# Order of TensorE work in one step of the edge phase: segment scans, reciprocal counts and the edge MLP

A Trainium2 kernel in raw Bass, reviewed for correctness before it was run.

## The reference

~~~python
import numpy as np
import jax
import jax.numpy as jnp
def _softmax(x, axis=-1):
    return jax.nn.softmax(x, axis=axis)
def _gelu(x):
    return jax.nn.gelu(x, approximate=True)
def _silu(x):
    return jax.nn.silu(x)
def _sigmoid(x):
    return jax.nn.sigmoid(x)
def _layernorm(x, axis=-1, eps=1e-05):
    m = jnp.mean(x, axis=axis, keepdims=True)
    v = jnp.var(x, axis=axis, keepdims=True)
    return (x - m) / jnp.sqrt(v + eps)
def _scatter_add(tgt, idx, src, axis=0):
    return tgt.at[idx].add(src)
def _segment_sum(src, seg, n):
    return jax.ops.segment_sum(src, seg, n)
kernel_name = 'mk_gnn_preln_d2_gnn_r64_64d637'
def setup_inputs(seed: int=0):
    np.random.seed(seed)
    _w = jnp.asarray
    def _rec_inputs():
        import jax
        import jax.numpy as jnp
        _gk = jax.random.key(seed)
        x = -0.0005121 + 1.001 * jax.random.normal(jax.random.fold_in(_gk, 1), (100000, 64), jnp.float32)
        src = jax.random.randint(jax.random.fold_in(_gk, 2), (50000,), 0, 100000, jnp.int32)
        dst = jax.random.randint(jax.random.fold_in(_gk, 3), (50000,), 0, 100000, jnp.int32)
        _o = jnp.argsort(dst, stable=True)
        src = src[_o]
        dst = dst[_o]
        edge_attr_32 = -5.16925e-05 + 1.00005 * jax.random.normal(jax.random.fold_in(_gk, 13), (50000, 32), jnp.float32)
        edge_weight = jax.random.uniform(jax.random.fold_in(_gk, 15), (50000,), jnp.float32, 0.0, 0.999999)
        return (x, src, dst, edge_attr_32, edge_weight)
    x, src, dst, edge_attr_32, edge_weight = _rec_inputs()
    def _L0_gnn_setup():
        import jax, jax.numpy as jnp
        import numpy as np
        N_NODES = 50000
        N_EDGES = 12500
        D_IN = 64
        D_OUT = 64
        key = jax.random.key(seed)
        k_feat, k_src, k_dst, k_ew, k_wn, k_bn, k_ws = jax.random.split(key, 7)
        feat = jax.random.normal(k_feat, (N_NODES, D_IN), dtype=jnp.float32)
        src = jax.random.randint(k_src, (N_EDGES,), 0, N_NODES, dtype=jnp.int64)
        dst = jax.random.randint(k_dst, (N_EDGES,), 0, N_NODES, dtype=jnp.int64)
        edge_weight = jax.random.uniform(k_ew, (N_EDGES,), dtype=jnp.float32)
        W_neigh = jax.random.normal(k_wn, (D_IN, D_OUT), dtype=jnp.float32) / np.sqrt(D_IN)
        b_neigh = jax.random.normal(k_bn, (D_OUT,), dtype=jnp.float32) * 0.01
        W_self = jax.random.normal(k_ws, (D_OUT, D_IN), dtype=jnp.float32) / np.sqrt(D_IN)
        return {'feat': feat, 'src': src, 'dst': dst, 'edge_weight': edge_weight, 'W_neigh': W_neigh, 'b_neigh': b_neigh, 'W_self': W_self}
    _L0_gnn_all = _L0_gnn_setup()
    _L0_gnn_in = {k: v for k, v in _L0_gnn_all.items() if k in ('W_neigh', 'b_neigh', 'W_self')}
    del _L0_gnn_all
    def _L1_gnn_setup():
        import jax, jax.numpy as jnp
        import numpy as np
        N_NODES = 100000
        N_EDGES = 50000
        EDGE_OUT = 32
        HID = 128
        NODE_OUT = 64
        N_GRAPHS = 16
        key = jax.random.key(seed)
        ks = jax.random.split(key, 9)
        x = jax.random.normal(ks[0], (N_NODES, 64), dtype=jnp.float32)
        edge_index = jax.random.randint(ks[1], (2, N_EDGES), 0, N_NODES, dtype=jnp.int64)
        edge_attr = jax.random.normal(ks[2], (N_EDGES, EDGE_OUT), dtype=jnp.float32)
        u = jax.random.normal(ks[3], (N_GRAPHS, 1), dtype=jnp.float32)
        batch = jnp.sort(jax.random.randint(ks[4], (N_NODES,), 0, N_GRAPHS, dtype=jnp.int64))
        d_in = 3 * EDGE_OUT + 1
        W1 = jax.random.normal(ks[5], (d_in, HID), dtype=jnp.float32) / np.sqrt(d_in)
        b1 = jnp.zeros((HID,), dtype=jnp.float32)
        W2 = jax.random.normal(ks[6], (HID, NODE_OUT), dtype=jnp.float32) / np.sqrt(HID)
        b2 = jnp.zeros((NODE_OUT,), dtype=jnp.float32)
        return {'x': x, 'edge_index': edge_index, 'edge_attr': edge_attr, 'u': u, 'batch': batch, 'W1': W1, 'b1': b1, 'W2': W2, 'b2': b2}
    _L1_gnn_all = _L1_gnn_setup()
    _L1_gnn_in = {k: v for k, v in _L1_gnn_all.items() if k in ('u', 'W1', 'b1', 'W2', 'b2')}
    del _L1_gnn_all
    return {'x': x, 'src': src, 'dst': dst, 'edge_attr_32': edge_attr_32, 'edge_weight': edge_weight, 'L0_gnn_W_neigh': _L0_gnn_in['W_neigh'], 'L0_gnn_b_neigh': _L0_gnn_in['b_neigh'], 'L0_gnn_W_self': _L0_gnn_in['W_self'], 'L1_gnn_u': _L1_gnn_in['u'], 'L1_gnn_W1': _L1_gnn_in['W1'], 'L1_gnn_b1': _L1_gnn_in['b1'], 'L1_gnn_W2': _L1_gnn_in['W2'], 'L1_gnn_b2': _L1_gnn_in['b2']}
def reference(x, src, dst, edge_attr_32, edge_weight, L0_gnn_W_neigh, L0_gnn_b_neigh, L0_gnn_W_self, L1_gnn_u, L1_gnn_W1, L1_gnn_b1, L1_gnn_W2, L1_gnn_b2):
    import jax
    import jax.numpy as jnp
    def _L0_gnn_ref(feat, src, dst, edge_weight, W_neigh, b_neigh, W_self):
        import jax, jax.numpy as jnp
        import numpy as np
        N_NODES = 50000
        N_EDGES = 12500
        D_IN = 64
        D_OUT = 64
        msg = feat[src] * edge_weight[:, None]
        agg = jax.ops.segment_sum(msg, dst, num_segments=feat.shape[0])
        neigh_feat = agg @ W_neigh + b_neigh
        self_feat = feat @ W_self.T
        return neigh_feat + self_feat
    def _L1_gnn_ref(x, edge_index, edge_attr, u, batch, W1, b1, W2, b2):
        import jax, jax.numpy as jnp
        import numpy as np
        N_NODES = 100000
        N_EDGES = 50000
        EDGE_OUT = 32
        HID = 128
        NODE_OUT = 64
        N_GRAPHS = 16
        N = x.shape[0]
        row = edge_index[0]
        seg_sum = jax.ops.segment_sum(edge_attr, row, num_segments=N)
        seg_max = jax.ops.segment_max(edge_attr, row, num_segments=N)
        cnt = jax.ops.segment_sum(jnp.ones((edge_attr.shape[0], 1), edge_attr.dtype), row, num_segments=N)
        seg_mean = seg_sum / jnp.maximum(cnt, 1.0)
        seg_max = jnp.where(cnt > 0, seg_max, 0.0)
        h = jnp.concatenate([seg_sum, seg_max, seg_mean, u[batch]], axis=1)
        h = jax.nn.relu(h @ W1 + b1)
        return h @ W2 + b2
    edge_index = jnp.stack([src, dst])
    batch0 = jnp.zeros((100000,), jnp.int32)
    h = jnp.maximum(_layernorm(x, axis=-1), 0.0)
    x = x + _L0_gnn_ref(h, src, dst, edge_weight, L0_gnn_W_neigh, L0_gnn_b_neigh, L0_gnn_W_self)
    h = jnp.maximum(_layernorm(x, axis=-1), 0.0)
    x = x + _L1_gnn_ref(h, edge_index, edge_attr_32, L1_gnn_u, batch0, L1_gnn_W1, L1_gnn_b1, L1_gnn_W2, L1_gnn_b2)
    return x
_drawn_inputs = setup_inputs
def setup_inputs(seed=0):
    import zlib
    import numpy as np
    out = dict(_drawn_inputs(seed))
    spreads = {'L1_gnn_b1': (0.0, 0.1), 'L1_gnn_b2': (0.0, 0.1)}
    factors = {'L0_gnn_b_neigh': 6.786}
    for name, (base, spread) in spreads.items():
        noise = np.random.default_rng([zlib.crc32(name.encode()), seed]).standard_normal(out[name].shape)
        drawn = base * np.exp(spread * noise) if base else spread * noise
        out[name] = jnp.asarray(drawn.astype(out[name].dtype))
    for name, factor in factors.items():
        out[name] = (out[name] * factor).astype(out[name].dtype)
    return out
~~~

## The kernel before

This version passed the check below.

Parts that the change does not touch are left out, as marked.

~~~python
import math
from contextlib import ExitStack
import concourse.bass as bass
from concourse import mybir
F32 = mybir.dt.float32
BF16 = mybir.dt.bfloat16
F16 = mybir.dt.float16
I32 = mybir.dt.int32
U32 = mybir.dt.uint32
ALU = mybir.AluOpType
ACT = mybir.ActivationFunctionType
AX = mybir.AxisListType.X
P = 128
GT = 8
DIGIT = 32
FLT_MAX = 3.4028234663852886e38
EPS = 1e-5
class Own:
    def __init__(self, sem, paced):
        self.sem, self.paced, self.done, self.n, self.at, self.per = sem, paced, 0, 0, None, 0
    def fold(self):
        self.done += self.n
# ... lines 23 to 42 left out
    def __call__(self, ins):
        value = self.note(ins)
        self.eng.wait_ge(self.sem, value)
        if self.paced is not None and not isinstance(value, int):
            self.eng.sem_inc(self.paced, 1)
def graph_layers(nc, x, src, dst, attr, weight, w_neigh, b_neigh, w_self, u, w1, b1, w2, b2, out):
    N, D = x.shape
    E, DE = attr.shape
    HID = w1.shape[1]
    KU = 3 * DE
    FT = E // P
    TAIL = E - FT * P
    NW = -(-N // P)
    LASTN = N - (NW - 1) * P
    NG = 2 * (-(-(FT + 1) // (2 * GT)))
    NT = NG * GT
    FG = FT // GT
    RT = FT - FG * GT
    RE = DE + 1
    PARTS = 3
    KEY = PARTS * D // 2
    RM = KEY + 1
    LANES = DIGIT * DIGIT
    assert D == 64 and DE == 32 and HID == P and 0 < TAIL < P and NW <= LANES and FG % 2 == 0
    ctx = ExitStack()
    with ctx:
        def sb(name, shape, dt=F32):
            return ctx.enter_context(nc.sbuf_tensor(name, shape, dt))
        def sem(name):
            return ctx.enter_context(nc.semaphore(name))
        def dram(name, shape, dt=F32):
            return nc.dram_tensor(name, shape, dt, kind="Internal").ap()
        ROWS = E + P + 48
# ... lines 76 to 121 left out
        CODES = ("lane", "dst", "node")
# ... lines 123 to 184 left out
        ps = [ctx.enter_context(nc.psum_tensor(f"ps{n}", [P, 512], F32)) for n in range(8)]
# ... lines 186 to 196 left out
        TRIPS = NG // 2
# ... lines 198 to 295 left out
        def rank_act(act, own, r, stage=None):
# ... lines 297 to 300 left out
            def step(g, b, count):
                own.step(g, 2 + (stage is not None))
                act.wait_ge(r["h"], g + 1)
                act.sem_inc(paced["act"], 1)
# ... lines 305 to 314 left out
                act.sem_inc(r["t_used"], 1)
                if stage is not None:
                    if isinstance(g, int) and g == 0:
                        own.skip()
                    else:
# ... lines 320 to 363 left out
        def norm_scale(dve, own, b, count, scale):
            dve.wait_ge(ln["root"], count)
            own(nc.vector.reciprocal(stat[b][:, 2, :], stat[b][:, 3, :]))
            if scale is not None:
                own(nc.vector.tensor_tensor(stat[b][:, 2, :], stat[b][:, 2, :], scale, ALU.mult))
            return nc.vector.scalar_tensor_tensor(h[b][:, :, :], xc[b][:, :, :], 0.0, wide(stat[b][:, 2, :]),
# ... lines 370 to 399 left out
        ATTR_LOADS = FG // 2 + 2
        MG = FG + 1
# ... lines 402 to 407 left out
        with nc.Block() as block:
# ... lines 409 to 564 left out
            def _(pe):
                def tally(g, b, first=False, final=False):
                    pe.wait_ge(hg["oh"], g + 1)
                    for c in range(3):
                        for k in range(GT):
                            last = nc.tensor.matmul(ps[c][0:DIGIT, 0:DIGIT], oh_hi[b][:, c, k, :], oh_lo[b][:, c, k, :],
                                                    start=(first and k == 0), stop=(final and k == GT - 1))
                    last.then_inc(hg["used"], 1)
                pe.wait_ge(made["const"], 1)
# ... lines 574 to 599 left out
        with nc.Block() as block:
# ... lines 601 to 661 left out
            def _(dve):
# ... lines 663 to 669 left out
                def step(g, b, count):
# ... lines 671 to 675 left out
                    dve.sem_inc(msg["x_used"], 1)
                    if isinstance(g, int) and g == 0:
                        for _ in range(3):
                            own.skip()
# ... lines 680 to 731 left out
                own.fold()
                done = own.done
                with act.If(act.value_load(unsorted_i[0:1, 0:1], min_val=0, max_val=1) > 0):
                    rank_act(act, own, r_dst)
                    own.fold()
                with act.Else():
                    act.sem_inc(own.sem, own.done - done)
        with nc.Block() as block:
            @block.gpsimd
            def _(pool):
                own = own_waits(pool, "pool")
                scatter_rows(pool, by_node.rearrange("p t c -> (p t) c"), to_node)
            @block.sync
            def _(sp):
                sp.dma_start(rows[:, 0:FT, :], by_lane[:, 0:FT, :]).then_inc(loaded["lane"], 16)
                sp.dma_start(rows[0:TAIL, FT, :], by_lane[0:TAIL, FT, :]).then_inc(loaded["lane"], 16)
                sp.wait_ge(loaded["lane"], 32)
            @block.vector
            def _(dve):
                own = own_waits(dve, "dve")
                dve.wait_ge(loaded["lane"], 32)
                own(nc.vector.tensor_copy(code_i[:, 0:NT], rows[:, :, DE]))
                own(nc.vector.tensor_scalar(code_i[:, :], code_i[:, :], 7, None, ALU.arith_shift_right))
                digits_of(own, "node", code_i)
                rank_dve(dve, own, r_node, "node", idx_node)
            @block.tensor
            def _(pe):
                rank_pe(pe, r_node)
            @block.scalar
            def _(act):
                own = own_waits(act, "act")
                def stage(g, b, count):
                    act.wait_ge(r_node["idx"], g + 1)
                    act.sem_inc(paced["act"], 1)
                    stage_rows(act, own, idx_node, to_node, g, b, count)
                act.wait_ge(loaded["lane"], 32)
                rank_act(act, own, r_node, stage)
        QT = 4
        QG = -(-(FT + 1) // QT)
        QR = FT - (QG - 1) * QT
        q = {n: sem(f"q_{n}") for n in ("staged", "a_ps", "a_used", "s_used", "flags", "scanned", "run", "cnt_ps", "inv",
                                        "inv_ps", "u", "sums", "h_ps", "hid", "v_ps", "row")}
        v_out = [sem(f"v_out{b}") for b in range(2)]
        assert QG % 2 == 0 and QG * QT + QT <= NT
        c_ps = [ps[4][:, QT * b:QT * b + QT] for b in range(2)]
        def over_edges(eng, step):
            step(0, 0, 1)
            step(1, 1, 1)
            with eng.Fori(0, QG // 2 - 2) as i:
                for b in range(2):
                    step(i * 2 + (2 + b), b, i + 2)
            step(QG - 2, 0, QG // 2)
            step(QG - 1, 1, QG // 2)
        with nc.Block() as block:
            @block.sync
            def _(sp):
                sp.dma_start(rows[:, 0:FT, :], by_node[:, 0:FT, :]).then_inc(loaded["node"], 16)
                sp.dma_start(rows[0:TAIL, FT, :], by_node[0:TAIL, FT, :]).then_inc(loaded["node"], 16)
                sp.wait_ge(made["node_copy"], 1)
                sp.dma_start(near_f[1:P, :], node_f[0:P - 1, :]).then_inc(loaded["shift"], 16)
                sp.dma_start(near_f[0:1, 1:NT], node_f[P - 1:P, 0:NT - 1]).then_inc(loaded["shift"], 16)
                sp.wait_ge(made["sign"], 1)
                sp.dma_start(near_f[0:P - 1, :], node_f[1:P, :]).then_inc(loaded["shift"], 16)
                sp.dma_start(near_f[P - 1:P, 0:NT - 1], node_f[0:1, 1:NT]).then_inc(loaded["shift"], 16)
                def store(g, b):
                    sp.wait_ge(q["row"], g + 1)
                    sp.sem_inc(paced["sp"], 1)
                    sp.dma_start(mlp_row[bass.ds(g * (QT * P), QT * P), :].rearrange("(t p) c -> p t c", p=P),
                                 v_row[b][:, :, :]).then_inc(v_out[b], 16)
                prime(sp, v_out)
                with sp.Fori(0, QG // 2 - 1) as i:
                    for b in range(2):
                        store(i * 2 + b, b)
                store(QG - 2, 0)
                sp.wait_ge(q["row"], QG)
                sp.dma_start(mlp_row[(QG - 1) * QT * P:FT * P, :].rearrange("(t p) c -> p t c", p=P),
                             v_row[1][:, 0:QR, :]).then_inc(v_out[1], 16)
                sp.dma_start(mlp_row[FT * P:E, :], v_row[1][0:TAIL, QR, :]).then_inc(v_out[1], 16)
                sp.wait_ge(v_out[0], 16 * (QG // 2 + 1))
                sp.wait_ge(v_out[1], 16 * (QG // 2 + 2))
            @block.gpsimd
            def _(pool):
                own = own_waits(pool, "pool")
                def stage(g, b):
                    pool.wait_ge(q["a_used"], g + 1)
                    pool.sem_inc(paced["pool"], 1)
                    nc.gpsimd.tensor_copy(
                        s_st[b][:, :, :], sign_b[:, bass.ds(g * QT, QT)].unsqueeze(2).to_broadcast([P, QT, KU]))
                    own(nc.gpsimd.tensor_copy(
                        a_st[b][:, :, 0:2 * DE].rearrange("p t (n c) -> p t n c", n=2),
                        rows[:, bass.ds(g * QT, QT), 0:DE].unsqueeze(2).to_broadcast([P, QT, 2, DE])))
                    pool.sem_inc(q["staged"], 1)
                pool.wait_ge(made["keys"], 1)
                stage(0, 0)
                with pool.Fori(0, QG // 2) as i:
                    own.loop(i, 2)
                    for b in range(2):
                        stage(i * 2 + (b + 1), 1 - b)
                    own.end(QG // 2)
            @block.vector
            def _(dve):
                own = own_waits(dve, "dve")
                own(nc.vector.memset(near_f[0:1, 0:1], -3.0))
                dve.wait_ge(loaded["node"], 32)
                own(nc.vector.tensor_copy(node_f[:, :], rows[:, :, DE]))
                dve.sem_inc(made["node_copy"], 1)
                for t in (run[1], uT[1]):
                    own(nc.vector.memset(t[:, :], 0.0))
                dve.wait_ge(loaded["shift"], 32)
                own(nc.vector.tensor_tensor(near_f[:, :], near_f[:, :], node_f[:, :], ALU.is_equal))
                own(nc.vector.tensor_scalar(sign_b[:, :], near_f[:, :], 2.0, -1.0, ALU.mult, ALU.add))
                own(nc.vector.memset(near_f[:, :], -3.0))
                dve.sem_inc(made["sign"], 1)
                dve.wait_ge(loaded["shift"], 64)
                own(nc.vector.tensor_tensor(near_f[:, :], near_f[:, :], node_f[:, :], ALU.is_equal))
                own(nc.vector.tensor_scalar(key_v[:, :], node_f[:, :], 1.0, None, ALU.add))
                own(nc.vector.tensor_tensor(near_f[:, :], near_f[:, :], key_v[:, :], ALU.mult))
                own(nc.vector.tensor_tensor(key_v[:, :], node_f[:, :], near_f[:, :], ALU.subtract))
                dve.sem_inc(made["keys"], 1)
                def mean(g, b, g1):
                    dve.wait_ge(q["inv_ps"], g1)
                    own(nc.vector.tensor_tensor(uT[b][2 * DE:KU, :], run[b][0:DE, :], ps[5][0:DE, :], ALU.mult))
                    dve.sem_inc(q["u"], 1)
                def row_value(g, b, g1, count):
                    dve.wait_ge(q["v_ps"], g1)
                    dve.wait_ge(v_out[b], count * 16)
                    nc.vector.tensor_copy(v_row[b][:, :, KEY], key_v[:, bass.ds(g * QT, QT)])
                    return own.note(nc.vector.tensor_tensor(
                        sq[:, 0:QT, :], ps[6 + b][:, 0:QT * D].rearrange("p (k c) -> p k c", c=D),
                        c0b[:, :].unsqueeze(1).to_broadcast([P, QT, D]), ALU.subtract))
                def row_parts(b, valued):
                    dve.wait_ge(own.sem, valued)
                    split(own, v_row[b][:, :, :], sq[:, 0:QT, :], rest[:, 0:QT, :]).then_inc(q["row"], 1)
                def step(g, b, count):
                    own.step(g, 8)
                    first = isinstance(g, int) and g == 0
                    c = 1 - b
                    dve.wait_ge(q["flags"], g + 1)
                    own(nc.vector.tensor_tensor_scan(run[b][:, :], keep[b][:, :], aT[b][:, :], run[c][:, 511:512],
                                                     ALU.mult, ALU.add))
                    dve.sem_inc(q["run"], 1)
                    if first:
                        own.skip()
                    else:
                        mean(g - 1, c, g)
                    maxed = own.note(nc.vector.tensor_tensor_scan(
                        uT[b][DE:2 * DE, :], cut[b][DE:2 * DE, :], aT[b][DE:2 * DE, :], uT[c][DE:2 * DE, 511:512],
                        ALU.min, ALU.max))
                    early = isinstance(g, int) and g < 2
                    if early:
                        own.skip()
                    else:
                        valued = row_value(g - 2, b, g - 1, count - 1)
                    dve.wait_ge(own.sem, maxed)
                    dve.sem_inc(q["scanned"], 1)
                    dve.wait_ge(q["cnt_ps"], g + 1)
                    own(nc.vector.reciprocal(inv[b][:, :], c_ps[b]))
                    dve.sem_inc(q["inv"], 1)
                    if early:
                        for _ in range(3):
                            own.skip()
                    else:
                        row_parts(b, valued)
                own.fold()
                over_edges(dve, step)
                own.steps_end(QG)
                mean(QG - 1, 1, QG)
                for b in range(2):
                    row_parts(b, row_value(QG - 2 + b, b, QG - 1 + b, QG // 2))
            @block.tensor
            def _(pe):
                def transposes(g, b):
                    pe.wait_ge(q["staged"], g + 1)
                    pe.wait_ge(q["s_used"], g + 1)
                    for k in range(QT):
                        nc.tensor.matmul(ps[0][0:KU, P * k:P * k + P], a_st[b][:, k, :], ident[:, :], start=True, stop=True)
                    for k in range(QT):
                        last = nc.tensor.matmul(ps[1][0:KU, P * k:P * k + P], s_st[b][:, k, :], identb[:, :],
                                                start=True, stop=True)
                    last.then_inc(q["a_ps"], 1)
                def hidden(g, b, g1):
                    pe.wait_ge(q["u"], g1)
                    pe.wait_ge(q["sums"], g1)
                    nc.tensor.matmul(ps[2 + b][:, :], w1_sb[:, :], uT[b][:, :], start=True, stop=True).then_inc(q["h_ps"], 1)
                def outer(g, b, g1):
                    pe.wait_ge(q["hid"], g1)
                    for k in range(QT):
                        last = nc.tensor.matmul(ps[6 + b][:, D * k:D * k + D], hid[b][:, P * k:P * k + P], w2_sb[:, :],
                                                start=True, stop=True)
                    last.then_inc(q["v_ps"], 1)
                def step(g, b, count):
                    pe.wait_ge(q["run"], g + 1)
                    for k in range(QT):
                        last = nc.tensor.matmul(c_ps[b][:, k:k + 1], run[b][2 * DE:2 * DE + 1, P * k:P * k + P],
                                                ones[2 * DE:2 * DE + 1, 0:1], start=True, stop=True)
                    last.then_inc(q["cnt_ps"], 1)
                    if not (isinstance(g, int) and g < 2):
                        outer(g - 2, b, g - 1)
                    if not (isinstance(g, int) and g == 0):
                        hidden(g - 1, 1 - b, g)
                    pe.wait_ge(q["inv"], g + 1)
                    for k in range(QT):
                        last = nc.tensor.matmul(ps[5][0:DE, P * k:P * k + P], inv[b][:, k:k + 1].to_broadcast([P, DE]),
                                                ident[:, :], start=True, stop=True)
                    last.then_inc(q["inv_ps"], 1)
                    if not (isinstance(g, int) and g == QG - 1):
                        transposes(g + 2, b)
                transposes(0, 0)
                transposes(1, 1)
                over_edges(pe, step)
                outer(QG - 2, 0, QG - 1)
                hidden(QG - 1, 1, QG)
                outer(QG - 1, 1, QG)
            @block.scalar
            def _(act):
                own = own_waits(act, "act")
                act.sem_inc(q["a_used"], 2)
                act.sem_inc(q["s_used"], 1)
                act.sem_inc(q["scanned"], 2)
                def evacuate(g, b):
                    act.wait_ge(q["a_ps"], g + 1)
                    act.sem_inc(paced["act"], 1)
                    act.wait_ge(q["scanned"], g + 1)
                    act.sem_inc(paced["act"], 1)
                    nc.scalar.activation(aT[b][:, :], ps[0][0:KU, :], ACT.Copy)
                    nc.scalar.activation(keep[b][:, :], ps[1][0:KU, :], ACT.Relu)
                    own(nc.scalar.activation(cut[b][DE:2 * DE, :], ps[1][DE:2 * DE, :], ACT.Copy, scale=FLT_MAX))
                    act.sem_inc(q["flags"], 1)
                    act.sem_inc(q["s_used"], 1)
                    act.sem_inc(q["a_used"], 1)
                def relu(g, b, g1):
                    act.wait_ge(q["h_ps"], g1)
                    act.sem_inc(paced["act"], 1)
                    own(nc.scalar.activation(hid[b][:, :], ps[2 + b][:, :], ACT.Relu, bias=hbias[:, :]))
                    act.sem_inc(q["hid"], 1)
                def sums(g, b):
                    act.wait_ge(q["run"], g + 1)
                    act.sem_inc(paced["act"], 1)
                    own(nc.scalar.activation(uT[b][0:DE, :], run[b][0:DE, :], ACT.Copy))
                    act.sem_inc(q["sums"], 1)
                def step(g, b, count):
                    own.step(g, 3)
                    sums(g, b)
                    if isinstance(g, int) and g == 0:
                        own.skip()
                    else:
                        relu(g - 1, 1 - b, g)
                    if isinstance(g, int) and g == QG - 1:
                        own.skip()
                    else:
                        evacuate(g + 2, b)
                evacuate(0, 0)
                evacuate(1, 1)
                own.fold()
                over_edges(act, step)
                own.steps_end(QG)
                relu(QG - 1, 1, QG)
        RING = 4
        WG = -(-NW // GT)
        WF = (N // P) // GT
        WR = N // P - WF * GT
        MEAN = -(-E * P // N)
        CH = min(P, -(-(MEAN + 4 * math.isqrt(MEAN)) // 32) * 32)
        OWN_CHUNKS = 5
        ACT_CHUNKS = GT - OWN_CHUNKS
        AHEAD = RING - 1
        assert WF == WG - 1 and (WG - 2) % RING == 0
        tables = (message, mlp_row)
        def in_rows(at, shape, dt=F32):
            size = shape[0] * shape[1] * (shape[2] if len(shape) > 2 else 1)
            flat = rows[:, :, :].rearrange("p t c -> p (t c)")[:, at:at + size]
            if dt == BF16:
                flat = flat.bitcast(BF16)
            if len(shape) == 2:
                return flat.rearrange("p (k c) -> p k c", k=shape[0])
            return flat.rearrange("p (n k c) -> p n k c", n=shape[0], k=shape[1])
        XW, MW = GT * D, 2 * GT * RM
        x_in = [in_rows(b * XW, (GT, D)) for b in range(RING)]
        y = [in_rows((RING + b) * XW, (GT, D)) for b in range(RING)]
        chunk = [in_rows(2 * RING * XW + b * MW, (2, GT, RM)) for b in range(RING)]
        parts = [in_rows(2 * RING * XW + b * MW, (2, GT, RM), BF16) for b in range(RING)]
        assert 2 * RING * XW + RING * MW <= NT * RE
        w = {n: sem(f"win_{n}") for n in ("x_short", "rows_used", "biased", "pick0", "pick1", "h", "hT_ps", "hT", "o_ps", "y")}
        x_loaded = [sem(f"win_x_loaded{b}") for b in range(RING)]
        rows_loaded = [sem(f"win_rows_loaded{b}") for b in range(RING)]
        own_loaded = [sem(f"win_own_loaded{b}") for b in range(RING)]
        stored = [sem(f"win_stored{b}") for b in range(RING)]
        def over_windows(eng, step, before=2, after=0):
            for g in range(before):
                step(g, g % RING, g // RING + 1)
            with eng.Fori(0, (WG - before - after) // RING) as i:
                for j in range(before, before + RING):
                    step(i * RING + j, j % RING, i + (j // RING + 1))
            for g in range(WG - after, WG):
                step(g, g % RING, g // RING + 1)
        def nodes_of(table, g):
            return table[bass.ds(g * (GT * P), GT * P), :].rearrange("(k p) c -> p k c", p=P)
        def last_nodes(table):
            return (table[WF * GT * P:(WF * GT + WR) * P, :].rearrange("(k p) c -> p k c", p=P), table[N - N % P:N, :])
        with nc.Block() as block:
            @block.sync
            def _(sp):
                at = [sp.alloc_register(f"at{k}") for k in range(GT)]
                def step(g, b, count):
                    sp.reg_load(at, starts[0:1, 0, bass.ds(g * GT, GT)])
                    sp.wait_ge(ln["centred"], g + (MG + 1 - RING))
                    sp.sem_inc(paced["sp"], 1)
                    sp.wait_ge(w["biased"], g + 1)
                    sp.sem_inc(paced["sp"], 1)
                    if isinstance(g, int) and g == WG - 1:
                        full, short = last_nodes(x)
                        sp.dma_start(x_in[b][0:N % P, WR, :], short).then_inc(w["x_short"], 16)
                        sp.wait_ge(w["x_short"], 16)
                        sp.dma_start(x_in[b][:, 0:WR, :], full).then_inc(x_loaded[b], 16)
                    else:
                        sp.dma_start(x_in[b][:, :, :], nodes_of(x, g)).then_inc(x_loaded[b], 16)
                    sp.wait_ge(w["rows_used"], g + 1)
                    sp.sem_inc(paced["sp"], 1)
                    for k in range(GT):
                        sp.dma_start(chunk[b][0:CH, 0, k, :], message[bass.ds(sp.snap(at[k]), CH), :]).then_inc(rows_loaded[b], 16)
                over_windows(sp, step, 1, 1)
            @block.gpsimd
            def _(pool):
                at = [pool.alloc_register(f"own_at{k}") for k in range(OWN_CHUNKS)]
                pool.sem_inc(w["biased"], RING)
                def load(g, b):
                    k0 = GT - OWN_CHUNKS
                    pool.reg_load(at, starts[0:1, 1, bass.ds(g * GT + k0, OWN_CHUNKS)])
                    pool.wait_ge(w["rows_used"], g + 1)
                    pool.sem_inc(paced["pool"], 1)
                    for k in range(OWN_CHUNKS):
                        pool.dma_start(chunk[b][0:CH, 1, k0 + k, :], mlp_row[bass.ds(pool.snap(at[k]), CH), :]).then_inc(own_loaded[b], 16)
                def step(g, b, count):
                    if not (isinstance(g, int) and g + AHEAD >= WG):
                        load(g + AHEAD, (b + AHEAD) % RING)
                    pool.wait_ge(x_loaded[b], count * 16)
                    pool.sem_inc(paced["pool"], 1)
                    pool.wait_ge(stored[b], count * 16)
                    pool.sem_inc(paced["pool"], 1)
                    nc.gpsimd.tensor_tensor(y[b][:, :, :], x_in[b][:, :, :], biasb[:, :].unsqueeze(1).to_broadcast([P, GT, D]),
                                            ALU.add).then_inc(w["biased"], 1)
                for g in range(AHEAD):
                    load(g, g)
                over_windows(pool, step, 0, 2 + RING)
            @block.vector
            def _(dve):
                own = own_waits(dve, "dve")
                def finish(g, b, g1):
                    dve.wait_ge(w["o_ps"], g1)
                    dve.wait_ge(w["biased"], g1 + RING)
                    nc.vector.tensor_tensor(y[b][:, :, :], y[b][:, :, :], ps[4 + b][:, :].rearrange("p (k c) -> p k c", c=D),
                                            ALU.add).then_inc(w["y"], 1)
                def one_hot(n, c):
                    nc.vector.tensor_tensor(pick[c][0:CH, n, :, :], iota_n[0:CH, :].unsqueeze(1).to_broadcast([CH, GT, P]),
                                            near[c][0:CH, n, :].unsqueeze(2).to_broadcast([CH, GT, P]),
                                            ALU.is_equal).then_inc(w[f"pick{n}"], 1)
                def step(g, b, count):
                    own.step(g, 4)
                    c = b % 2
                    dve.wait_ge(x_loaded[b], count * 16)
                    norm_centre(own, c, x_in[b])
                    dve.wait_ge(rows_loaded[b], count * (16 * (2 * GT - OWN_CHUNKS)))
                    dve.wait_ge(own_loaded[b], count * (16 * OWN_CHUNKS))
                    own(nc.vector.tensor_tensor(
                        near[c][0:CH, :, :], chunk[b][0:CH, :, :, KEY],
                        first_of[0:CH, bass.ds(g * GT, GT)].unsqueeze(1).to_broadcast([CH, 2, GT]), ALU.subtract))
                    one_hot(0, c)
                    norm_sum(dve, c, g + (MG + 1))
                    if not (isinstance(g, int) and g < 2):
                        finish(g - 2, (b - 2) % RING, g - 1)
                    one_hot(1, c)
                    norm_scale(dve, own, c, g + (MG + 1), None).then_inc(w["h"], 1)
                own.fold()
                over_windows(dve, step)
                own.steps_end(WG)
                for g in (WG - 2, WG - 1):
                    finish(g, g % RING, g + 1)
            @block.tensor
            def _(pe):
                pe.sem_inc(w["rows_used"], RING)
                def selves(g, b):
                    pe.wait_ge(w["hT"], g + 1)
                    for k in range(4):
                        last = nc.tensor.matmul(ps[4 + b][:, P * k:P * k + P], hT[b % 2][:, k, :], wsT2[:, :],
                                                start=False, stop=(k == 3))
                    last.then_inc(w["o_ps"], 1)
                def step(g, b, count):
                    for n in range(2):
                        if n == 1 and not (isinstance(g, int) and g == 0):
                            selves(g - 1, (b - 1) % RING)
                        pe.wait_ge(w[f"pick{n}"], g + 1)
                        for k in range(GT):
                            for part in range(PARTS):
                                last = nc.tensor.matmul(
                                    ps[4 + b][:, D * k:D * k + D], pick[b % 2][0:CH, n, k, :], parts[b][0:CH, n, k, D * part:D * part + D],
                                    start=(n == 0 and k == 0 and part == 0), stop=False)
                    last.then_inc(w["rows_used"], 1)
                    pe.wait_ge(w["h"], g + 1)
                    transpose_h(pe, b % 2, w["hT_ps"])
                over_windows(pe, step)
                selves(WG - 1, (WG - 1) % RING)
            @block.scalar
            def _(act):
                prime(act, stored)
                def store(g, b, g1):
                    act.wait_ge(w["y"], g1)
                    act.sem_inc(paced["act"], 1)
                    if isinstance(g, int) and g == WG - 1:
                        full, short = last_nodes(out)
                        act.dma_start(full, y[b][:, 0:WR, :]).then_inc(stored[b], 16)
# ... lines 1142 to 1151 left out
                def step(g, b, count):
                    norm_square(act, b % 2, g + (MG + 1))
                    norm_root(act, b % 2, g + (MG + 1))
                    if not (isinstance(g, int) and g + AHEAD >= WG):
                        load(g + AHEAD, (b + AHEAD) % RING)
                    if not (isinstance(g, int) and g < 2):
                        store(g - 2, (b - 2) % RING, g - 1)
                    act.wait_ge(w["hT_ps"], g + 1)
# ... lines 1160 to 1233 left out
_INS = ['x', 'src', 'dst', 'edge_attr_32', 'edge_weight', 'L0_gnn_W_neigh', 'L0_gnn_b_neigh', 'L0_gnn_W_self',
        'L1_gnn_u', 'L1_gnn_W1', 'L1_gnn_b1', 'L1_gnn_W2', 'L1_gnn_b2']
_OUTS = [((100000, 64), 'float32')]
def kernel(**inputs):
# ... lines 1238 to 1243 left out
    for name in _INS:
        a = _np.ascontiguousarray(inputs[name])
        arrays[f"in_{name}_dram"] = a
        args.append(nc.dram_tensor(f"in_{name}_dram", a.shape, _mybir.dt.from_np(a.dtype), kind="ExternalInput").ap())
    for i, (shape, dtype) in enumerate(_OUTS):
        dt = _mybir.dt.from_np(_np.dtype(dtype))
        args.append(nc.dram_tensor(f"out_{i}_dram", shape, dt, kind="ExternalOutput").ap())
# ... lines 1251 to 1254 left out
~~~

## The change

The edge phase is a software pipeline over 98 groups of 512 edges, in which TensorE transposes staged edges, counts segments, broadcasts reciprocals and runs two MLP layers. The change issues the transposes of group g+2 before TensorE waits for the reciprocal of group g. TensorE then has useful work while VectorE finishes its scan and reciprocal, and ScalarE receives the next transposed group sooner.

~~~diff
--- before.py
+++ after.py
@@ -928,15 +928,15 @@
                     if not (isinstance(g, int) and g < 2):
                         outer(g - 2, b, g - 1)
                     if not (isinstance(g, int) and g == 0):
                         hidden(g - 1, 1 - b, g)
+                    if not (isinstance(g, int) and g == QG - 1):
+                        transposes(g + 2, b)
                     pe.wait_ge(q["inv"], g + 1)
                     for k in range(QT):
                         last = nc.tensor.matmul(ps[5][0:DE, P * k:P * k + P], inv[b][:, k:k + 1].to_broadcast([P, DE]),
                                                 ident[:, :], start=True, stop=True)
                     last.then_inc(q["inv_ps"], 1)
-                    if not (isinstance(g, int) and g == QG - 1):
-                        transposes(g + 2, b)
                 transposes(0, 0)
                 transposes(1, 1)
                 over_edges(pe, step)
                 outer(QG - 2, 0, QG - 1)
~~~

## The check

The check is the build for the chip, then a run in the instruction-level simulator with its race detector on. The run must end, and the outputs must be finite and agree with the reference within bounds. The ways it can end:

A. it passes
B. a data race: two accesses to the same memory (SBUF, PSUM or DRAM) that nothing orders, a PSUM bank conflict among them
C. a semaphore race: a wait that different increments can meet, or an increment or clear that is not ordered with a wait and can change what the wait sees
D. deadlock or hang: instructions wait on each other for ever, whether the build finds the cycle, the simulator stops, or the run times out
E. NaN or inf turns up in an output or on the way
F. wrong values: finite, but they differ from the reference by more than the check allows
G. a read of memory that was never written or still holds another tile's data, or an access out of bounds
H. the build refuses the kernel: no space, an operand or instruction that the hardware rules do not allow, or a check of the builder such as low-precision accumulation
I. the chip stops the program with an error

## The review, before the run

Sizes: E = 50000, FT = 390, TAIL = 80, QT = 4, QG = 98, NT = 400. Steps 0, 1, 96 and 97 are unrolled, and the `Fori` covers 2 to 95. A TensorE step g is now: counts, `outer(g-2)`, `hidden(g-1)`, `transposes(g+2)`, the wait on `inv`, then the broadcast into `ps[5]`.

**Deadlock (largest risk of a reorder).** `transposes(g+2)` waits for `staged` >= g+3 and `s_used` >= g+3.
- `s_used` starts at 1, so g+3 means that `evacuate(g+1)` is done. ScalarE runs it in step g-1.
- `evacuate(g+1)` needs `a_ps` >= g+2, from `transposes(g+1)` in TensorE step g-1. It also needs `scanned` >= g+2; that semaphore starts at 2, so VectorE step g-1 supplies it.
- That VectorE step needs `inv_ps` >= g-1 (TensorE step g-2) and `v_ps` >= g-2 (`outer(g-3)`, TensorE step g-1).
- ScalarE's `relu(g-2)` before it needs `hidden(g-2)`, TensorE step g-1.
- `staged` >= g+3 needs `a_used` >= g+3. It starts at 2, so this is `evacuate(g)`.

Nothing here waits for `inv` or `inv_ps` of step g, so there is no cycle. In the other direction, all that VectorE's reciprocal needs from TensorE step g is `cnt_ps` >= g+1 and `v_ps` >= g-1, both issued before the moved block.

**First and last trips.** At g = 0, `transposes(2, 0)` needs `s_used` >= 3, which `evacuate(0)` and `evacuate(1)` give from the initial `scanned` of 2. At g = 96, `transposes(98, 0)` needs `staged` >= 99. GpSimd stages 0 to 98, which is 99 increments. Step 97 still skips the call. Increment totals are unchanged.

**`ps[0]`, `ps[1]`.** TensorE writes and ScalarE reads. The write of g+2 follows `evacuate(g+1)` through `s_used`, raised after `own(...)` on the last of the three activations. The `inv` wait never provided this order.

**`aT`, `keep`, `cut`.** `a_ps` = g+3 can now arrive before VectorE's step g has finished. `evacuate(g+2)` would overwrite the operands of scans g. It also waits on `scanned` >= g+3, raised after `dve.wait_ge(own.sem, maxed)`, and the run scan was waited for earlier. Safe. This place deserves the least trust, because the old order partly covered it.

**`uT`.** The max scan of step g overwrites what `hidden(g-2)` read. It follows `mean(g-1)`, which waits `inv_ps` >= g. That increment is on a matmul of TensorE step g-1, issued after `hidden(g-2)`, and this order is kept. The Trainium skill page "TensorE: Matmul & The Clock Gate" says that matmuls complete in program order. ScalarE's `sums(g)` is covered by the `h_ps` wait in `relu(g-2)`.

**`ps[5]`, `inv`.** The write of step g still follows `pe.wait_ge(q["inv"], g + 1)`, after VectorE's waited `mean(g-1)`. `inv[b]` is rewritten at g+2, after `mean(g)` has waited `inv_ps` >= g+1.

**Bank conflicts.** The moved transposes can now overlap VectorE reading `c_ps` in `ps[4]` or `ps[6 + b]`. They write banks 0 and 1, so the bank × quadrant rule of the skill page "PSUM — Partial Sum Buffer" holds. The `ps[5]` matmul can overlap ScalarE reading banks 0 and 1, which is also disjoint. `c_ps` of g+1 waits `run` >= g+2, after the waited reciprocal of g.

**`a_st`, `s_st`.** Stage g+4 waits for `evacuate(g+2)`, hence for the transposes that read them. Buffer declarations are left out, but GpSimd already wrote these concurrently with VectorE, so the move exposes no new aliasing there.

**`hid`, `ps[2+b]`, `ps[6+b]`.** `outer` and `hidden` keep their order and waits.

**Semaphores.** No semaphore gains a new incrementing engine, and each wait keeps its value.

**Numerics, shapes, build.** The operands, flags and slices are the same, and only the issue order differs.

A 94, B 2, C 1, D 2, E 0, F 0.5, G 0.3, H 0.1, I 0.1.

Forecast: A

## The result

The version failed with a data race.

~~~text
RaceCondition: Single-core race (core 0)
WRITE(aT0) without proper synchronization with prior op READ(aT0) which is DVE instruction #2469, but this WRITE is only synchronized with DVE instructions through #2468.
Prior Instruction I-2747 : DVE TensorScalarPtr out=[dt.float32@uT0_set+16384:[[512, 32], [1, 512]]] in=[dt.float32@work0_set+66560:[[2048, 32], [1, 512]], dt.float32@uT1_set+16895:[[512, 32], [1, 1]], dt.float32@aT0_set+16384:[[512, 32], [1, 512]]] op0=AluOpType.min reverse0=False op1=AluOpType.max reverse1=False apply_transpose=False is_tensor_scalar_addr=False is_scalar_tensor_tensor=True is_tensor_tensor_scan=True negate_second_output=False  update:S[own_dve]++1
Current Instruction I-3220 : ACT Activation out=[dt.float32@aT0_set:[[512, 96], [1, 512]]] in=[dt.float32@ps0_set:[[512, 96], [1, 512]], 0, 1, 0] func=ActivationFunctionType.Copy 
~~~

## The repair

A later version passed the same check. Against the failing version:

~~~diff
--- before.py
+++ after.py
@@ -872,27 +872,28 @@
                     dve.sem_inc(q["run"], 1)
                     if first:
                         own.skip()
                     else:
                         mean(g - 1, c, g)
                     maxed = own.note(nc.vector.tensor_tensor_scan(
                         uT[b][DE:2 * DE, :], cut[b][DE:2 * DE, :], aT[b][DE:2 * DE, :], uT[c][DE:2 * DE, 511:512],
                         ALU.min, ALU.max))
                     early = isinstance(g, int) and g < 2
+                    dve.wait_ge(q["cnt_ps"], g + 1)
+                    inverted = own.note(nc.vector.reciprocal(inv[b][:, :], c_ps[b]))
+                    dve.wait_ge(own.sem, maxed)
+                    dve.sem_inc(q["scanned"], 1)
+                    dve.wait_ge(own.sem, inverted)
+                    dve.sem_inc(q["inv"], 1)
                     if early:
                         own.skip()
                     else:
                         valued = row_value(g - 2, b, g - 1, count - 1)
-                    dve.wait_ge(own.sem, maxed)
-                    dve.sem_inc(q["scanned"], 1)
-                    dve.wait_ge(q["cnt_ps"], g + 1)
-                    own(nc.vector.reciprocal(inv[b][:, :], c_ps[b]))
-                    dve.sem_inc(q["inv"], 1)
                     if early:
                         for _ in range(3):
                             own.skip()
                     else:
                         row_parts(b, valued)
                 own.fold()
                 over_edges(dve, step)
                 own.steps_end(QG)
                 mean(QG - 1, 1, QG)
~~~

## Which parts matter

Each of these was run through the same check:

- only the part of the repair at lines 881 to 881 (from `if early:`) of the failing version: was refused by the build ("AssertionError: (9, 8) /   line 902, in _: over_edges(dve, step) /   line 779, in over_edges: step(1, 1, 1)")
- only the part of the repair at lines 885 to 889 (from `dve.wait_ge(own.sem, maxed)`) of the failing version: was refused by the build ("AssertionError: (7, 8) /   line 891, in _: over_edges(dve, step) /   line 779, in over_edges: step(1, 1, 1)")

## Why

**The fault.** The two lines that clash are `nc.scalar.activation(aT[b][:, :], ps[0][0:KU, :], ACT.Copy)` in `evacuate`, and the max scan noted as `maxed`. The tool names exactly these: the Activation writes `aT0`, and the prior op is the `min`/`max` scan from `aT0` and `uT1` into `uT0`. In `evacuate` two waits come before that write: `a_ps` from TensorE and `scanned` from VectorE.

**Why `scanned` does not prove the scan is done.** In steps 0 and 1 the order on VectorE is: note the max scan, `own.skip()`, `dve.wait_ge(own.sem, maxed)`, `dve.sem_inc(q["scanned"], 1)`.

The body of `skip` is left out, but the counts show what it must do. Step 0 has three real noted instructions: the run scan, the max scan and the reciprocal. It has five skips (one, one, three), and `own.step(g, 8)` expects eight. The refusals `(9, 8)` and `(7, 8)`, raised on entering `step(1, 1, 1)`, fit this: one reciprocal too many, and one missing. Steady trips raise `own.sem` by eight, so a skip must raise it too, or later waits would never be met.

Let D be the count before step 0. The run scan makes D+1 and its skip D+2. The max scan is noted as D+3, and the next skip stands for D+4. The wait asks for D+3. It can be met by D+2 plus the skip, with the scan still in flight. `scanned` then reaches 3, the value `evacuate(2, 0)` waits for. The order so carried ends just before the scan, which is what "only synchronized with DVE instructions through #2468" says.

The message gives no trip. `aT0` means b = 0, and step 0 is the only early step with b = 0. Step 1 has the same pattern on `aT1`.

**Why the earlier version passed.** There `transposes(g + 2, b)` followed `pe.wait_ge(q["inv"], g + 1)`. In step 0 `inv` follows a wait for D+5, the reciprocal's value. That total needs the scan, the skip and the reciprocal together, so it cannot be reached early. `a_ps` therefore carried the scan's completion to ScalarE. The move cut that path and left only `scanned`. The weak wait was already in the VectorE code; the change exposed it.

**The repair.** It moves the wait for `maxed` and the increment of `scanned` above `own.skip()`. Between the scan and its wait there is now only the reciprocal, a VectorE instruction queued behind the scan in the engine's strict FIFO, so D+3 means that the scan has finished. This is a cure: the semaphore now tells the truth, and the moved transposes stay where they were.

The repaired version also shows that the checker accepts a wait for `maxed` with a later noted VectorE instruction in flight. That points away from `row_value` in the steady trips and towards the skip.

Hoisting the reciprocal, with the name `inverted` and its wait, is not needed by this argument. It puts another instruction between the scan and the wait and lets `inv` go out before `row_value`. A smaller repair would move only `dve.wait_ge(own.sem, maxed)` and `dve.sem_inc(q["scanned"], 1)` above `if early:` (not run).

**Not settled.** The two part runs do not separate cure from rest. Each half alone duplicates or drops the reciprocal, and the build refuses it on the count before any race could be checked. How `skip` raises the semaphore is inferred.

## On a chip

It could do harm: the skill page "PSUM — Partial Sum Buffer" says a sequencer-only increment can fire while an earlier engine instruction is still in flight, so ScalarE might overwrite `aT` and `cut` under the scan and give wrong maxima in the first groups. This assumes that `skip` is such an increment, which the code shown only implies. Whether the transposes and ScalarE's earlier work would in practice outlast the scan is not shown.

## The review in hindsight

The review reached the right buffer and called it the place that "deserves the least trust, because the old order partly covered it". The step that went wrong is: "It also waits on `scanned` >= g+3, raised after `dve.wait_ge(own.sem, maxed)`, and the run scan was waited for earlier. Safe." It assumed that reaching `maxed` means that the max scan has completed.

In the printed step, `if early: own.skip()` stands between the note and that wait. The body of `skip` is left out, but `own.step(g, 8)` with three real instructions and five skips in step 0 shows that a skip adds to the same count. Counting `own.sem` through step 0 would have shown that the wait could be met without the scan.

The review did walk the first and last trips, but only for `s_used` and `staged`. "No semaphore gains a new incrementing engine" is true, yet it does not ask which increments on VectorE's own semaphore can meet one wait.

## What to carry to other kernels

When a reorder removes a wait from a path, list every ordering that path carried for others, then prove the remaining semaphore on its own. For a wait on a running count, check that no increment issued after the awaited instruction can fill in for it. Look hardest at padding increments in the first and last trips, since a sequencer-only increment does not wait for the engine to finish. Issue such padding after the wait it could satisfy.
